# A change to a kernel

A Trainium2 kernel in raw Bass. Each change is traced through the code before it is run; then its result is given, and at the end why.

## The inputs

From the reference program:

~~~python
kernel_name = 'mk_adaln_d2_jaxref_r8_6cb7f1'
~~~

The reference program's inputs, by name, type and shape:

~~~text
L0_attn_x: float32 [8, 1024, 128]
L0_attn_time_decay: float32 [128]
L0_attn_time_first: float32 [128]
L0_attn_time_mix_k: float32 [128]
L0_attn_time_mix_v: float32 [128]
L0_attn_time_mix_r: float32 [128]
L0_attn_Wk: float32 [128, 128]
L0_attn_Wv: float32 [128, 128]
L0_attn_Wr: float32 [128, 128]
L0_attn_Wo: float32 [128, 128]
L0_ffn_centroids: float32 [8, 128]
L0_ffn_w1: float32 [8, 128, 512]
L0_ffn_b1: float32 [8, 512]
L0_ffn_w2: float32 [8, 512, 128]
L0_ffn_b2: float32 [8, 128]
L0_ffn_gamma: float32 [8, 128]
L0_ffn_beta: float32 [8, 128]
L0_c: float32 [8, 128]
L0_wmod: float32 [128, 768]
L1_attn_Wq: float32 [3, 128, 128]
L1_attn_bq: float32 [3, 128]
L1_attn_Wk: float32 [3, 128, 128]
L1_attn_bk: float32 [3, 128]
L1_attn_Wv: float32 [3, 128, 128]
L1_attn_bv: float32 [3, 128]
L1_attn_Wo: float32 [3, 128, 128]
L1_attn_bo: float32 [3, 128]
L1_attn_omega: float32 [3, 8, 4]
L1_attn_ln1_g: float32 [3, 128]
L1_attn_ln1_b: float32 [3, 128]
L1_attn_ln2_g: float32 [3, 128]
L1_attn_ln2_b: float32 [3, 128]
L1_attn_W1: float32 [3, 128, 512]
L1_attn_bf1: float32 [3, 512]
L1_attn_W2: float32 [3, 512, 128]
L1_attn_bf2: float32 [3, 128]
L1_ffn_tile_sigs: float32 [8, 32]
L1_ffn_W: float32 [8, 128, 128]
L1_ffn_b: float32 [8, 128]
L1_c: float32 [8, 128]
L1_wmod: float32 [128, 768]
~~~

## The kernel

This version passes the check below. Parts that the changes do not touch are left out, as marked.

~~~python
from contextlib import ExitStack
import numpy as np
import concourse.bass as bass
from concourse import mybir
F32 = mybir.dt.float32
I32 = mybir.dt.int32
U32 = mybir.dt.uint32
ALU = mybir.AluOpType
ACT = mybir.ActivationFunctionType
AX = mybir.AxisListType.X
P = 128
NB, SEQ, D = 8, 1024, 128
CPB = SEQ // P
NCHUNK = NB * CPB
GC = 4
G = GC * P
# ... lines 17 to 20 left out
FT = FF // P
SA, CA, GA, SB, CB, GB = range(6)
# ... lines 23 to 25 left out
HQ = 4
# ... lines 27 to 39 left out
PT, DPOS = 8, 32
# ... lines 41 to 76 left out
def position_code():
# ... lines 78 to 84 left out
class Steps:
    def __init__(self, eng, sem, per_step):
        self.eng, self.sem, self.per_step, self.base, self.k = eng, sem, per_step, 0, 0
    def begin(self, step, before=0):
        self.base, self.k = step * self.per_step + before, 0
    def mark(self, ins):
        ins.then_inc(self.sem, 1)
        self.k += 1
    def wait(self):
        self.eng.wait_ge(self.sem, self.base + self.k)
    def done(self, ins):
        self.mark(ins)
        self.wait()
    def end(self):
        assert self.k == self.per_step, (self.k, self.per_step)
class Mem:
    def __init__(self, nc, ctx):
        self.nc, self.ctx = nc, ctx
    def sb(self, name, shape, dt=F32):
        return self.ctx.enter_context(self.nc.sbuf_tensor(name, shape, dt))
    def sem(self, name):
        return self.ctx.enter_context(self.nc.semaphore(name))
def modulation(k, block, row, batch):
    return k.mod[:, block, :, :].rearrange("p r b -> p (r b)")[:, bass.ds(batch + row * NB, 1)]
def cst(k, name):
    return k.const[:, slice(*CONST[name])]
class Kept:
    pass
def row_of(ap, n=GC):
    return ap.unsqueeze(1).to_broadcast([P, n, D])
def setup(nc, k, ins):
    with ExitStack() as ctx:
        m = Mem(nc, ctx)
        squares = m.sb("squares", [P, 4, D])
        tiles_w = m.sb("tiles_w", [P, PT, D])
        wmod = [m.sb(f"wmod{i}", [P, 6 * D]) for i in range(2)]
        cT = m.sb("cT", [P, 2, NB])
        ce = m.sb("ce", [P, 2, NB])
        cd = m.sb("cd", [P, 2, NB])
        silu = m.sb("silu", [P, 2, NB])
        mix = m.sb("mix", [P, 3])
        unmix = m.sb("unmix", [P, 3])
# ... lines 127 to 132 stand in the diff
        gate_sign = m.sb("gate_sign", [P, G])
        gate_size = m.sb("gate_size", [P, G])
        small = m.sem("small_loaded")
        big = m.sem("big_loaded")
# ... lines 137 to 142 stand in the diff
        n_small, n_big, n_late = [0], [0], [0]
        rows = [(0, GA, k.ga0), (0, GB, k.gb0), (1, CA, k.ca1), (1, SA, k.sa1), (1, GA, k.ga1), (1, GB, k.gb1)]
        with nc.Block() as block:
            @block.sync
            def _(sp):
                def load(dst, src):
                    sp.dma_start(dst, src).then_inc(small, 16)
                    n_small[0] += 16
                load(k.const[:], ins["constants"])
                for i in range(2):
                    load(cT[:, i, :], ins[f"L{i}_c"].rearrange("b k -> k b"))
                    load(wmod[i][:], ins[f"L{i}_wmod"])
                for i, name in enumerate(("Wk", "Wv", "Wr", "Wo")):
                    load(squares[:, i, :], ins[f"L0_attn_{name}"])
                for i, name in enumerate(("k", "v", "r")):
                    load(mix[:, i:i + 1], ins[f"L0_attn_time_mix_{name}"].unsqueeze(1))
                load(decay[:], ins["L0_attn_time_decay"].unsqueeze(1))
# ... lines 160 to 165 stand in the diff
                for b in range(NB):
                    sp.dma_start(k.x[:, b * CPB:(b + 1) * CPB, :],
                                 ins["L0_attn_x"][b].rearrange("(c p) d -> p c d", p=P)).then_inc(big, 16)
                    n_big[0] += 16
            @block.scalar
            def _(act):
                def load(dst, src):
                    act.dma_start(dst, src).then_inc(late, 16)
                    n_late[0] += 16
                for i, name in enumerate(("Wq", "Wk", "Wv", "Wo")):
                    load(k.w4[:, i, :, :], ins[f"L1_attn_{name}"].rearrange("l c d -> c l d"))
                load(k.w1[:], ins["L1_attn_W1"].rearrange("l c f -> c l f"))
                load(k.w2[:], ins["L1_attn_W2"].rearrange("l (t f) d -> f (l t) d", f=P).rearrange("f (l t) d -> f l t d", l=L))
                load(k.bf1[:], ins["L1_attn_bf1"].rearrange("l (t f) -> f (l t)", f=P).rearrange("f (l t) -> f l t", l=L))
# ... lines 180 to 185 left out
                nc.scalar.activation(ce[:], cT[:], ACT.Exp, scale=-1.0).then_inc(exps, 1)
                nc.scalar.activation(edecay[:], decay[:], ACT.Exp).then_inc(exps, 1)
            @block.vector
            def _(dve):
                st = Steps(dve, own, 0)
                dve.wait_ge(small, n_small[0])
                dve.wait_ge(exps, 2)
                st.mark(nc.vector.memset(k.zero[:], 0.0))
                st.done(nc.vector.tensor_scalar(cd[:], ce[:], 1.0, None, ALU.add))
                st.done(nc.vector.reciprocal(cd[:], cd[:]))
                nc.vector.tensor_tensor(silu[:], cd[:], cT[:], ALU.mult).then_inc(silu_ready, 1)
                st.mark(nc.vector.tensor_scalar(k.w[:], edecay[:], -1.0, None, ALU.mult))
                st.done(nc.vector.tensor_scalar(unmix[:], mix[:], -1.0, 1.0, ALU.mult, ALU.add))
                st.done(nc.vector.tensor_tensor(k.uw[:], k.first[:], k.w[:], ALU.add))
# ... lines 200 to 212 stand in the diff
                    st.mark(nc.vector.tensor_scalar(k.mixed[:, 1, i, :], k.ps[0][:, i * D:(i + 1) * D], unmix[:, i:i + 1], None, ALU.mult))
                nc.vector.tensor_copy(k.woT[:], k.ps[0][:, 3 * D:4 * D]).then_inc(emptied, 1)
                for j in range(2):
                    dve.wait_ge(filled, 2 + j)
                    nc.vector.tensor_copy(k.tilesT[:, 4 * j:4 * j + 4, :], k.ps[1 + j][:].rearrange("p (t o) -> p t o", o=D)).then_inc(emptied, 1)
                dve.wait_ge(filled, 4)
                nc.vector.tensor_copy(k.mod[:].rearrange("p l r b -> p (l r b)"), k.ps[3][:, 0:2 * 6 * NB]).then_inc(emptied, 1)
                dve.wait_ge(emptied, 4)
                for i in range(2):
                    for r in (CA, CB):
                        st.mark(nc.vector.tensor_scalar(k.mod[:, i, r, :], k.mod[:, i, r, :], 1.0, None, ALU.add))
                j = 4
                for _, r, dst in rows:
                    for half in range(2):
# ... lines 227 to 229 left out
                        if r in (GA, GB):
                            st.wait()
# ... lines 232 to 243 left out
            def _(pe):
                pe.wait_ge(small, n_small[0])
                ident = cst(k, "ident")
                for i in range(4):
                    last = nc.tensor.transpose(k.ps[0][:, i * D:(i + 1) * D], squares[:, i, :], ident)
                last.then_inc(filled, 1)
                for j in range(2):
# ... lines 251 to 262 stand in the diff
                        if j >= 8:
                            pe.wait_ge(emptied, j - 7)
                        for b in range(4):
                            last = nc.tensor.matmul(k.ps[j % 8][:, b * D:(b + 1) * D],
                                                    silu[:, i, 4 * half + b:4 * half + b + 1].to_broadcast([P, P]),
                                                    wmod[i][:, r * D:(r + 1) * D], start=True, stop=True)
# ... lines 269 to 274 left out
def statistics(nc, x_of, stats, mv, n=GC):
    for c in range(n):
        nc.vector.bn_stats(stats[:, c, :], x_of(c))
    nc.vector.drain()
    for c in range(n):
        last = nc.vector.bn_aggr(mv[:, c, :], stats[:, c, :])
    return last
def inverse_deviation(nc, st, k, rstd, mv, n=GC):
    st.done(nc.gpsimd.tensor_tensor(rstd[:], mv[:, :, 1], cst(k, "eps")[:, 0:n], ALU.add))
    return nc.gpsimd.tensor_tensor(rstd[:], rstd[:], cst(k, "minus_half")[:, 0:n], ALU.pow)
def normalise(nc, x_of, mv, rstd, xn):
    for c in range(GC):
        last = nc.vector.tensor_scalar(xn[:, c, :], x_of(c), mv[:, c, 0:1], rstd[:, c:c + 1], ALU.subtract, ALU.mult)
    return last
def load_experts(nc, sp, k, ins, loaded):
# ... lines 290 to 298 left out
    for dst, src in pieces:
        sp.dma_start(dst, src).then_inc(loaded, 16)
    sp.wait_ge(loaded, 16 * len(pieces))
def mixer(nc, k, ins):
    with ExitStack() as ctx:
        m = Mem(nc, ctx)
        two = range(2)
        xn = [m.sb(f"mx_xn{s}", [P, GC, D]) for s in two]
        stats = [m.sb(f"mx_stats{s}", [P, GC, 6]) for s in two]
        mv = [m.sb(f"mx_mv{s}", [P, GC, 2]) for s in two]
        rstd = [m.sb(f"mx_rstd{s}", [P, GC]) for s in two]
        hT = [m.sb(f"mx_hT{s}", [P, 1 + G]) for s in two]
# ... lines 311 to 321 left out
        shift = [m.sb(f"mx_shift{s}", [P, GC]) for s in two]
        upd = [m.sb(f"mx_upd{s}", [P, GC, D]) for s in two]
        (stats_ready, rstd_ready, xn_ready, xT_ready, hT_ready, kvr_ready, diff_ready, er_ready, ex_ready, scans_done, den_ready, inverse_ready,
         rw_ready, out_ready, upd_ready, x_done) = (m.sem("mx_" + n) for n in (
             "stats_ready", "rstd_ready", "xn_ready", "xT_ready", "hT_ready", "kvr_ready", "diff_ready", "er_ready", "ex_ready", "scans_done",
             "den_ready", "inverse_ready", "rw_ready", "out_ready", "upd_ready", "x_done"))
        loaded = m.sem("experts_loaded")
        vec_steps = m.sem("mx_vector_steps")
        act_steps = m.sem("mx_scalar_steps")
        pool_steps = m.sem("mx_pool_steps")
        A, K, V, R = range(4)
        bank = lambda s, i: k.ps[4 * s + i]
# ... lines 334 to 342 left out
        first = [Group(s, 0, 0) for s in two]
        with nc.Block() as block:
# ... lines 345 to 348 left out
            def _(dve):
                st = Steps(dve, vec_steps, HALVES * 2 * (2 + 3 + 3))
                def input_statistics(g):
                    statistics(nc, lambda c: k.x[:, bass.ds(g.chunk + c, 1), :].squeeze(1), stats[g.s], mv[g.s]).then_inc(stats_ready, 1)
                def exponents(g):
# ... lines 354 to 361 left out
                    nc.vector.scalar_tensor_tensor(diff[s][:], pp[s][:, 0:G], k.first[:, 0:1], bank(s, K)[:],
                                                   ALU.subtract, ALU.subtract).then_inc(diff_ready, 1)
# ... lines 364 to 391 left out
                with dve.Fori(0, PAIRS) as it:
                    st.begin(it, before)
                    for now, then in groups(it):
                        if now[0].half > 0:
                            dve.wait_ge(x_done, now[0].count)
# ... lines 397 to 404 left out
                        for g in now:
                            dve.wait_ge(out_ready, g.count + 1)
                            nc.vector.tensor_tensor(upd[g.s][:], bank(g.s, A)[:].rearrange("p (c d) -> p c d", d=D),
                                                    row_of(k.ga0[:, bass.ds(g.batch, 1), :].squeeze(1)), ALU.mult).then_inc(upd_ready, 1)
                    st.end()
            @block.scalar
            def _(act):
                st = Steps(act, act_steps, HALVES * 2 * (1 + 1))
                def front(pair):
# ... lines 414 to 416 left out
                    for g in pair:
                        act.wait_ge(rstd_ready, g.count + 1)
                        for c in range(GC):
                            last = nc.scalar.activation(xn[g.s][:, c, :], k.x[:, bass.ds(g.chunk + c, 1), :].squeeze(1), ACT.Identity,
                                                        bias=shift[g.s][:, c:c + 1], scale=rstd[g.s][:, c:c + 1])
                        last.then_inc(xn_ready, 1)
                    st.wait()
                    for g in pair:
                        s = g.s
                        act.wait_ge(xT_ready, g.count + 1)
                        nc.scalar.activation(hT[s][:, 1:1 + G], bank(s, A)[:], ACT.Identity,
                                             bias=modulation(k, 0, SA, g.batch), scale=modulation(k, 0, CA, g.batch)).then_inc(hT_ready, 1)
                    for g in pair:
# ... lines 430 to 433 left out
                        nc.scalar.activation(er[s][:], bank(s, R)[:], ACT.Exp, scale=-1.0).then_inc(er_ready, 1)
# ... lines 435 to 439 left out
                        nc.scalar.activation(ex[s][:], ex[s][:], ACT.Exp, scale=-1.0).then_inc(ex_ready, 1)
# ... lines 441 to 448 left out
            def _(pool):
                st = Steps(pool, pool_steps, HALVES * 2 * (3 + 3))
                def deviations(pair):
                    for g in pair:
                        s = g.s
                        pool.wait_ge(stats_ready, g.count + 1)
                        st.mark(nc.gpsimd.tensor_tensor(shift[s][:], mv[s][:, :, 0], cst(k, "minus_one")[:, 0:GC], ALU.mult))
                        st.done(inverse_deviation(nc, st, k, rstd[s], mv[s]))
                        nc.gpsimd.tensor_tensor(shift[s][:], shift[s][:], rstd[s][:], ALU.mult).then_inc(rstd_ready, 1)
# ... lines 458 to 466 left out
                with pool.Fori(0, PAIRS) as it:
                    st.begin(it, before)
                    for now, then in groups(it):
# ... lines 470 to 475 left out
                        for g in now:
                            x4 = k.x[:, bass.ds(g.chunk, GC), :]
                            pool.wait_ge(upd_ready, g.count + 1)
                            nc.gpsimd.tensor_tensor(x4, x4, upd[g.s][:], ALU.add).then_inc(x_done, 1)
                    st.end()
            @block.tensor
            def _(pe):
                def transposed(g):
                    pe.wait_ge(xn_ready, g.count + 1)
                    for c in range(GC):
                        last = nc.tensor.transpose(bank(g.s, A)[:, c * P:(c + 1) * P], xn[g.s][:, c, :], cst(k, "ident"))
                    last.then_inc(xT_ready, 1)
                def projections(g):
                    s = g.s
                    pe.wait_ge(hT_ready, g.count + 1)
# ... lines 491 to 513 left out
def experts(nc, k):
    with ExitStack() as ctx:
        m = Mem(nc, ctx)
        two = range(2)
        each = lambda name, shape, n=2, dt=F32: [m.sb(f"ex_{name}{i}", shape, dt) for i in range(n)]
# ... lines 519 to 522 left out
        xn, fT = each("xn", [P, GC, D]), each("fT", [P, G])
        stats, mv, rstd, shift = (m.sb(f"ex_{n}", [P, CPB] + w) for n, w in (("stats", [6]), ("mv", [2]), ("rstd", []), ("shift", [])))
# ... lines 525 to 530 left out
        posf, found, nothing = m.sb("ex_posf", [P, CPB]), each("found", [P, CPB], dt=U32), m.sb("ex_nothing", [P, CPB], U32)
# ... lines 532 to 545 left out
        past, before = (t[:, 0:TABLE * E].rearrange("p (t e) -> p t e", e=E) for t in (xs_all, y_all))
# ... lines 547 to 551 left out
        s_ = lambda name: m.sem("ex_" + name)
# ... lines 553 to 557 left out
        (w1_ready, tT_ready, tT_taken, h_ready, hid_act, hid_vec, y_sum, y_ready) = (
            s_(n) for n in ("w1_ready", "tT_ready", "tT_taken", "h_ready", "hid_scalar", "hid_vector", "y_sum", "y_ready"))
# ... lines 560 to 565 left out
        vec_route, vec_tiles, pool_route, pool_steps = s_("vector_route"), s_("vector_tiles"), s_("pool_route"), s_("pool_steps")
        bank = lambda s, i: k.ps[4 * s + i]
        A, B, C, N = range(4)
        by_chunk = lambda ap: ap.rearrange("p (c e) -> p c e", e=E)
        x_at = lambda c: k.x[:, bass.ds(c, 1), :].squeeze(1)
        LAST = NB - 1
        class Experts:
            def __init__(self, eng, name, n):
                self.eng, self.regs = eng, [eng.alloc_register(f"ex_{name}{i}") for i in range(n)]
            def load(self, first):
                self.eng.load(self.regs, tile_at[0:1, AT_E, bass.ds(first, len(self.regs))])
                return [self.eng.snap(r, min_val=0, max_val=E - 1) for r in self.regs]
        SPLIT = 6
        def batches(eng):
            with eng.Fori(0, NB // 2 - 1) as it:
                yield it * 2, it * 2 + 1, it * 2 + 2, 0
                yield it * 2 + 1, it * 2 + 2, it * 2 + 3, 1
            yield LAST - 1, LAST, None, 0
            yield LAST, None, None, 1
        with nc.Block() as block:
            @block.vector
            def _(dve):
# ... lines 588 to 596 left out
                def input_statistics(b):
                    statistics(nc, lambda c: x_at(b * CPB + c), stats, mv, CPB).then_inc(stats_ready, 1)
# ... lines 599 to 608 left out
                    st.done(nc.vector.tensor_tensor(ranked[:], ranked[:], cst(k, "rank8").unsqueeze(1).to_broadcast([P, CPB, E]), ALU.mult))
# ... lines 610 to 664 left out
                def result(n, e, q):
                    dve.wait_ge(y_room, n + 1)
                    nc.vector.tensor_copy(place[q][:], xs[q][:, NUMBER:NUMBER + 1])
                    dve.wait_ge(y_sum, n + 1)
                    st.done(nc.vector.tensor_tensor(yb[q], k.ps[6 + q % 2][:, 0:D], k.eb2[:].rearrange("p e d -> p (e d)")[:, bass.ds(e * D, D)], ALU.add))
                    nc.vector.tensor_scalar(yb[q], yb[q], xs[q][:, ALPHA:ALPHA + 1], None, ALU.mult).then_inc(y_ready, 1)
# ... lines 671 to 676 left out
                first = st.k
# ... lines 678 to 699 left out
            def _(pool):
                st = Steps(pool, pool_route, 0)
                def deviations(v, r, sh, seen, ready, b):
                    pool.wait_ge(seen, b + 1)
                    st.mark(nc.gpsimd.tensor_tensor(sh[:], v[:, :, 0], cst(k, "minus_one"), ALU.mult))
                    st.done(inverse_deviation(nc, st, k, r, v, CPB))
                    nc.gpsimd.tensor_tensor(sh[:], sh[:], r[:], ALU.mult).then_inc(ready, 1)
# ... lines 707 to 711 left out
                first = st.k
# ... lines 713 to 758 left out
            def _(act):
                def normalised(b):
                    act.wait_ge(rstd_ready, b + 1)
                    for c in range(CPB):
                        s, j = divmod(c, GC)
                        last = nc.scalar.activation(xn[s][:, j, :], x_at(b * CPB + c), ACT.Identity, bias=shift[:, c:c + 1], scale=rstd[:, c:c + 1])
                        if j == GC - 1:
                            last.then_inc(xn_ready, 1)
                def modulated(b):
                    act.wait_ge(xT_ready, b * 2 + 2)
                    for s in two:
                        nc.scalar.activation(fT[s][:], bank(s, A)[:], ACT.Identity,
                                             bias=modulation(k, 0, SB, b), scale=modulation(k, 0, CB, b)).then_inc(fT_ready, 1)
# ... lines 772 to 780 left out
                for b, after, then, i in batches(act):
# ... lines 782 to 786 left out
                    for c in range(CPB):
                        last = nc.scalar.activation(rows[i][:, c, 0:D], feats[:, bass.ds(b * CPB + c, 1), :].squeeze(1), ACT.Identity,
                                                    bias=fshift[:, c:c + 1], scale=frstd[:, c:c + 1])
# ... lines 790 to 795 left out
                def scaled_rows(n, at, i):
                    act.wait_ge(tT_ready, n + 1)
                    nc.scalar.activation(xsT[i][:], k.ps[4 + i][:, 0:P], ACT.Identity, bias=k.ebeta[:, bass.ds(at, 1)],
                                         scale=k.egamma[:, bass.ds(at, 1)]).then_inc(tT_taken, 1)
# ... lines 800 to 803 left out
                with act.Fori(0, TILES // TQ) as it:
                    e = experts_of.load(it * TQ)
                    for q in range(TQ):
                        n = it * TQ + q
                        act.wait_ge(h_ready, n + 1)
                        for t in range(FT - 1):
                            last = nc.scalar.activation(hidT[q % 2][:, t, :], k.ps[q % 2][:, t * P:(t + 1) * P], ACT.Relu,
                                                        bias=k.eb1[:, bass.ds(e[q] * FT + t, 1)])
# ... lines 812 to 814 left out
            def _(pe):
                ident = cst(k, "ident")
                def transposed(b):
                    for s in two:
                        pe.wait_ge(xn_ready, b * 2 + s + 1)
                        for c in range(GC):
                            last = nc.tensor.transpose(bank(s, A)[:, c * P:(c + 1) * P], xn[s][:, c, :], ident)
                        last.then_inc(xT_ready, 1)
# ... lines 823 to 839 left out
                    nc.tensor.matmul(bank(0, N)[:, 0:CPB * E], cst(k, "before"), flat, start=True, stop=True)
# ... lines 841 to 874 left out
            def _(sp):
# ... lines 876 to 886 left out
                def load(n, q):
                    at = sp.value_load(tile_at[0:1, AT_ROW, bass.ds(n, 1)], min_val=0, max_val=E * REGION + (NULLS - 1) * P)
                    sp.dma_start(xs[q], sorted_x[bass.ds(at, P), :]).then_inc(xs_loaded[q], 16)
# ... lines 890 to 906 left out
def attention(nc, k):
    with ExitStack() as ctx:
        m = Mem(nc, ctx)
        two = range(2)
        each = lambda name, shape: [m.sb(f"at_{name}{s}", shape) for s in two]
        xn = each("xn", [P, GC, D])
# ... lines 913 to 921 left out
        stats = each("stats", [P, GC, 6])
        mv = each("mv", [P, GC, 2])
        rstd = each("rstd", [P, GC])
        shift = each("shift", [P, GC])
# ... lines 926 to 937 left out
        attT, hT = sqq, qf
        hidden = qa
        hres = xn
        s_ = lambda name: m.sem("at_" + name)
# ... lines 942 to 950 left out
        vec_steps, pool_steps = m.sem("at_vector_steps"), m.sem("at_pool_steps")
        bank = lambda s, i: k.psum[:, (4 * s + i) * G:(4 * s + i + 1) * G]
# ... lines 953 to 965 left out
        def after(h, it, hf):
# ... lines 967 to 976 left out
        with nc.Block() as block:
            @block.vector
            def _(dve):
                st = Steps(dve, vec_steps, VEC_STEPS)
                x_at = lambda h: lambda c: k.x[:, bass.ds(h.chunk + c, 1), :].squeeze(1)
# ... lines 982 to 986 left out
                def slot(a, f, then=None):
# ... lines 988 to 1005 left out
                    for b in range(HQ):
                        q = slice(b * SUB, (b + 1) * SUB)
                        bias = k.rows[q, RBV, l, :].rearrange("p (a b d) -> p a b d", a=HQ, b=HQ)[:, :, b, :]
# ... lines 1009 to 1043 left out
                    if f and f.l == L - 1:
# ... lines 1045 to 1047 left out
                        x4 = k.x[:, bass.ds(f.chunk, GC), :]
# ... lines 1049 to 1076 left out
            def _(act):
                def slot(a, f, then):
                    s, n, l = a.s, a.count, a.l
                    gain, bias = ((modulation(k, 1, CA, a.batch), modulation(k, 1, SA, a.batch)) if l == 0 else
                                  (col(G2, l - 1), col(B2, l - 1)))
                    act.wait_ge(xT_ready, n + 1)
                    nc.scalar.activation(xT[s], bank(s, 0), ACT.Identity, bias=bias, scale=gain).then_inc(xT_taken, 1)
                    if f:
                        act.wait_ge(attT_ready, f.count + 1)
                        nc.scalar.activation(attT[f.s], bank(f.s, 0), ACT.Copy).then_inc(attT_taken, 1)
                    if l == 0 and f:
                        act.wait_ge(res_free, a.turn - 1)
                    for at, b, ready, taken, x, sq in ((0, BK, k_ready, ks_ready, ks[s], sqk[s]), (1, BQ, q_ready, qs_ready, qs[s], sqq[s])):
                        act.wait_ge(ready, n + 1)
                        nc.scalar.activation(x[:], bank(s, at), ACT.Identity, bias=col(b, l), scale=SCALE)
                        nc.scalar.activation(sq, bank(s, at), ACT.Square, bias=col(b, l), scale=SCALE).then_inc(taken, 1)
# ... lines 1093 to 1098 left out
                    if f:
                        act.wait_ge(hT_ready, f.count + 1)
                        nc.scalar.activation(hT[f.s][:], bank(f.s, 2), ACT.Identity, bias=col(B1, f.l), scale=col(G1, f.l)).then_inc(hT_taken, 1)
# ... lines 1102 to 1104 left out
                    for i in range(2):
                        act.wait_ge(kt_ready, n * 2 + i + 1)
                        nc.scalar.activation(kt[s][:, 8 * i:8 * i + 8, :].rearrange("p j f -> p (j f)"), pair(s, 1 - i), ACT.Copy).then_inc(kt_taken, 1)
                    if f:
                        for t in range(FT):
                            act.wait_ge(hid_ready, f.count * FT + t + 1)
                            nc.scalar.activation(hidden[f.s][:, t, :], bank(f.s, t), ACT.Relu, bias=k.bf1[:, f.l, t:t + 1]).then_inc(hid_taken, 1)
                    act.wait_ge(state_ready, n + 1)
                    nc.scalar.activation(carry[l][s][:], state[s][:, :, NSUB], ACT.Copy).then_inc(carry_ready, 1)
# ... lines 1114 to 1126 left out
            def _(pool):
                st = Steps(pool, pool_steps, POOL_STEPS)
                def mod_deviation(h):
                    pool.wait_ge(mod_stats, h.turn + 1)
                    inverse_deviation(nc, st, k, xrstd[h.s], xmv[h.s]).then_inc(mod_rstd, 1)
                def slot(a, f, then=None):
                    s, n, l = a.s, a.count, a.l
                    gain, bias = ((row_of(k.ca1[:, bass.ds(a.batch, 1), :].squeeze(1)), row_of(k.sa1[:, bass.ds(a.batch, 1), :].squeeze(1))) if l == 0 else
# ... lines 1135 to 1139 left out
                    if f:
                        s, n, l = f.s, f.count, f.l
                        pool.wait_ge(stats1, n + 1)
                        inverse_deviation(nc, st, k, rstd[s], mv[s]).then_inc(rstd1, 1)
# ... lines 1144 to 1150 left out
                        st.mark(nc.gpsimd.tensor_tensor(shift[s][:], mv[s][:, :, 0], cst(k, "minus_one")[:, 0:GC], ALU.mult))
                        st.done(inverse_deviation(nc, st, k, rstd[s], mv[s]))
                        nc.gpsimd.tensor_tensor(shift[s][:], shift[s][:], rstd[s][:], ALU.mult).then_inc(rstd2, 1)
# ... lines 1154 to 1168 left out
            def _(pe):
                ident = cst(k, "ident")
                mm = nc.tensor.matmul
                VFIRST = 5
                def transposed_input(h):
# ... lines 1174 to 1177 left out
                    last.then_inc(xT_ready, 1)
                def features(s, l, i, x, sq):
                    mm(bank(s, i), k.omega[:, l, :], x, start=True, stop=False)
                    mm(bank(s, i), cst(k, "half"), sq, start=False, stop=True).then_inc(feat_ready, 1)
# ... lines 1182 to 1198 left out
                def scores(s, n, i):
# ... lines 1200 to 1203 left out
                    last.then_inc(score_ready, 1)
# ... lines 1205 to 1218 left out
                def slot(a, f, then):
# ... lines 1220 to 1239 left out
                    if f:
# ... lines 1241 to 1243 left out
                        last.then_inc(hT_ready, 1)
                    pe.wait_ge(kexp_ready, n + 1)
                    keys(s, 0, range(4, 8))
                    if f:
                        pe.wait_ge(hT_taken, f.count + 1)
                        for t in range(FT):
                            mm(bank(f.s, t), k.w1[:, f.l, t * P:(t + 1) * P], hT[f.s][:], start=True, stop=True).then_inc(hid_ready, 1)
# ... lines 1251 to 1267 left out
                    transposed_input(then)
# ... lines 1269 to 1273 left out
                with pe.Fori(0, PAIRS) as it:
                    with pe.Fori(0, HALVES) as hf:
                        for a, f, then in slots(it, hf):
                            slot(a, f, then)
VEC_STEPS = 2 * (L * (1 + 2 + 2) + 1)
POOL_STEPS = 2 * (1 + L * (2 + 1 + 2 + 3) + 1)
def tiles(nc, k, ins, out):
# ... lines 1281 to 1413 stand in the diff
        ctx.enter_context(nc.allow_non_contiguous_dma(reason="small parameters that are loaded one channel to a partition"))
        m = Mem(nc, ctx)
        k.psum = ctx.enter_context(nc.psum_tensor("psum", [P, 8 * G], F32))
        k.ps = [k.psum[:, i * G:(i + 1) * G] for i in range(8)]
        k.const = m.sb("const", [P, NCONST])
        k.zero = m.sb("zero", [P, 1])
        k.x = m.sb("x", [P, NCHUNK, D])
        k.mod = m.sb("mod", [P, 2, 6, NB])
        k.ca1, k.sa1, k.ga1, k.gb1 = (m.sb(f"{r}1_rows", [P, NB, D]) for r in ("ca", "sa", "ga", "gb"))
        k.w4 = m.sb("attn_w", [P, 4, L, D])
        k.w1 = m.sb("attn_w1", [P, L, FF])
        k.w2 = m.sb("attn_w2", [P, L, FT, D])
        k.bf1 = m.sb("attn_bf1", [P, L, FT])
        k.cols = m.sb("attn_cols", [P, 6, L])
        k.rows = m.sb("attn_rows", [P, 7, L, D])
# ... lines 1429 to 1435 stand in the diff
            k.ew1 = m0.sb("expert_w1", [P, E, FF])
            k.ew2 = m0.sb("expert_w2", [P, E, FT, D])
            k.eb1 = m0.sb("expert_b1", [P, E * FT])
            k.eb2 = m0.sb("expert_b2", [P, E, D])
            k.egamma, k.ebeta, k.centroids = (m0.sb(r, [P, E]) for r in ("expert_gamma", "expert_beta", "centroids"))
            with ExitStack() as mixing:
                m1 = Mem(nc, mixing)
                k.ga0 = m1.sb("ga0_rows", [P, NB, D])
                k.mixed = m1.sb("mixed", [P, 2, 3, D])
                k.woT = m1.sb("woT", [P, D])
                k.w, k.uw, k.nuw, k.first = (m1.sb(r, [P, 1]) for r in ("w", "uw", "nuw", "first"))
# ... lines 1447 to 1455 left out
        else:
            stored = m.sem("stored")
            with nc.Block() as block:
                @block.sync
                def _(sp):
                    for b in range(NB):
                        sp.dma_start(out[b].rearrange("(c p) d -> p c d", p=P), k.x[:, b * CPB:(b + 1) * CPB, :]).then_inc(stored, 16)
                    sp.wait_ge(stored, 16 * NB)
def kernel(**inputs):
# ... lines 1465 to 1470 left out
    ins = {n: nc.dram_tensor(f"in_{n}", a.shape, mybir.dt.from_np(a.dtype), kind="ExternalInput").ap() for n, a in arrays.items()}
# ... lines 1472 to 1475 left out
~~~

## The check

Each version is built for the chip and then run in the instruction-level simulator with its race detector on. The run must end, and the outputs must be finite and agree with the reference within bounds. A version can fail by a data race, a semaphore race, a deadlock, NaN or inf, wrong values, a read of memory that it has not written, or a refusal by the build. The simulator fills memory that was never written with NaN and refuses most reads of bytes that still belong to an earlier tile.

## Change 1, to the kernel above

~~~diff
--- before.py
+++ after.py
@@ -127,6 +127,9 @@
         decay = m.sb("decay", [P, 1])
         edecay = m.sb("edecay", [P, 1])
         omega_rep = m.sb("omega_rep", [P, L, M // 2])
+        code = m.sb("position_code", [DPOS, SEQ])
+        sgn = m.sb("sgn", [DPOS, PT])
+        best = m.sb("best", [P, CPB])
         sgn_pos = m.sb("sgn_pos", [DPOS, PT])
         sgn_neg = m.sb("sgn_neg", [DPOS, PT])
         sigs = m.sb("sigs", [DPOS, PT])
@@ -137,6 +140,9 @@
         late = m.sem("late_loaded")
         exps = m.sem("setup_exps")
         silu_ready = m.sem("silu_ready")
+        sgn_ready = m.sem("sgn_ready")
+        score_ready = m.sem("score_ready")
+        score_taken = m.sem("score_taken")
         filled = m.sem("setup_filled")
         emptied = m.sem("setup_emptied")
         own = m.sem("setup_vector_steps")
@@ -160,6 +166,7 @@
                 load(k.first[:], ins["L0_attn_time_first"].unsqueeze(1))
                 load(tiles_w[:], ins["L1_ffn_W"].rearrange("t o d -> o t d"))
                 load(sigs[:], ins["L1_ffn_tile_sigs"].rearrange("t p -> p t"))
+                load(code[:], ins["position_code"])
                 for l in range(L):
                     for h in range(HEADS):
                         load(omega_rep[h * DH:(h + 1) * DH, l, :], ins["L1_attn_omega"][l])
@@ -200,13 +207,22 @@
                 st.mark(nc.vector.tensor_scalar(k.nuw[:], k.uw[:], -1.0, None, ALU.mult))
                 st.mark(nc.vector.tensor_scalar(sgn_pos[:], sigs[:], 0.0, None, ALU.is_gt))
                 st.done(nc.vector.tensor_scalar(sgn_neg[:], sigs[:], 0.0, None, ALU.is_lt))
-                st.mark(nc.vector.tensor_tensor(k.sgn[:], sgn_pos[:], sgn_neg[:], ALU.subtract))
+                nc.vector.tensor_tensor(sgn[:], sgn_pos[:], sgn_neg[:], ALU.subtract).then_inc(sgn_ready, 1)
                 for l in range(L):
                     for s in range(2):
                         st.mark(nc.vector.tensor_tensor(
                             k.omega[:, l, :].rearrange("p (h m) -> p h m", m=M)[:, :, s * 4:s * 4 + 4],
                             omega_rep[:, l, :].unsqueeze(1).to_broadcast([P, HEADS, M // 2]),
                             cst(k, "sign").rearrange("p (h m) -> p h m", m=M)[:, :, s * 4:s * 4 + 4], ALU.mult))
+                each = best[:].unsqueeze(2).to_broadcast([P, CPB, PT])
+                dve.wait_ge(score_ready, 1)
+                nc.vector.tensor_copy(k.choice[:], k.ps[7][:, 0:CPB * PT].rearrange("p (c t) -> p c t", t=PT)).then_inc(score_taken, 1)
+                dve.wait_ge(score_taken, 1)
+                st.done(nc.vector.tensor_reduce(best[:], k.choice[:], AX, ALU.max))
+                st.done(nc.vector.tensor_tensor(k.choice[:], k.choice[:], each, ALU.is_ge))
+                st.done(nc.vector.tensor_tensor(k.choice[:], k.choice[:], cst(k, "rank8").unsqueeze(1).to_broadcast([P, CPB, PT]), ALU.mult))
+                st.done(nc.vector.tensor_reduce(best[:], k.choice[:], AX, ALU.max))
+                st.done(nc.vector.tensor_tensor(k.choice[:], k.choice[:], each, ALU.is_equal))
                 dve.wait_ge(filled, 1)
                 for i in range(3):
                     st.mark(nc.vector.tensor_scalar(k.mixed[:, 0, i, :], k.ps[0][:, i * D:(i + 1) * D], mix[:, i:i + 1], None, ALU.mult))
@@ -251,12 +267,17 @@
                     for i in range(4):
                         last = nc.tensor.transpose(k.ps[1 + j][:, i * D:(i + 1) * D], tiles_w[:, 4 * j + i, :], ident)
                     last.then_inc(filled, 1)
+                pe.wait_ge(sgn_ready, 1)
+                for c in range(CPB):
+                    last = nc.tensor.matmul(k.ps[7][:, c * PT:(c + 1) * PT], code[:, c * P:(c + 1) * P], sgn[:], start=True, stop=True)
+                last.then_inc(score_ready, 1)
                 pe.wait_ge(silu_ready, 1)
                 for i in range(2):
                     for r in range(6):
                         at = (i * 6 + r) * NB
                         last = nc.tensor.matmul(k.ps[3][:, at:at + NB], wmod[i][:, r * D:(r + 1) * D], silu[:, i, :], start=True, stop=True)
                 last.then_inc(filled, 1)
+                pe.wait_ge(score_taken, 1)
                 j = 4
                 for i, r, _ in rows:
                     for half in range(2):
@@ -1281,133 +1302,172 @@
     with ExitStack() as ctx:
         m = Mem(nc, ctx)
         two = range(2)
-        NCH = SEQ // P
-        pe_sb = m.sb("ti_code", [DPOS, SEQ])
-        scores = m.sb("ti_scores", [P, NCH, PT])
-        best = m.sb("ti_best", [P, NCH])
-        choiceT = m.sb("ti_choiceT", [PT, SEQ])
+        each = lambda name, shape: [m.sb(f"ti_{name}{s}", shape) for s in two]
+        choiceT = m.sb("ti_choiceT", [P, SEQ])
         mask = m.sb("ti_mask", [P, PT, SEQ])
-        xn = [m.sb(f"ti_xn{s}", [P, GC, D]) for s in two]
-        hT = [m.sb(f"ti_hT{s}", [P, G]) for s in two]
-        masked = [m.sb(f"ti_masked{s}", [P, PT, G]) for s in two]
-        upd = [m.sb(f"ti_upd{s}", [P, GC, D]) for s in two]
-        stats = [m.sb(f"ti_stats{s}", [P, GC, 6]) for s in two]
-        mv = [m.sb(f"ti_mv{s}", [P, GC, 2]) for s in two]
-        rstd = [m.sb(f"ti_rstd{s}", [P, GC]) for s in two]
+        bias = m.sb("ti_bias", [P, CPB, D])
+        xn, hT, masked, upd = each("xn", [P, GC, D]), each("hT", [P, G]), each("masked", [P, PT, G]), each("upd", [P, GC, D])
+        stats, mv, rstd, shift = (m.sb(f"ti_{n}", [P, CPB] + w) for n, w in (("stats", [6]), ("mv", [2]), ("rstd", []), ("shift", [])))
         s_ = lambda name: m.sem("ti_" + name)
-        (code_loaded, score_ready, choice_ready, choiceT_ready, choiceT_taken, mask_ready, mask_taken, stats_ready, rstd_ready, xn_ready,
-         xT_ready, hT_ready, masked_v, masked_g, y_ready, upd_ready, x_done, stored) = (s_(n) for n in (
-             "code_loaded", "score_ready", "choice_ready", "choiceT_ready", "choiceT_taken", "mask_ready", "mask_taken", "stats_ready", "rstd_ready",
-             "xn_ready", "xT_ready", "hT_ready", "masked_vector", "masked_pool", "y_ready", "upd_ready", "x_done", "stored"))
-        vec_choice, pool_steps = s_("vector_choice"), s_("pool_steps")
+        (zeroed, choiceT_ready, choiceT_taken, mask_ready, mask_taken, bias_ready, stats_ready, rstd_ready, xn_ready, xT_ready, hT_ready,
+         masked_v, masked_g, y_ready, upd_ready, x_done, stored) = (s_(n) for n in (
+             "zeroed", "choiceT_ready", "choiceT_taken", "mask_ready", "mask_taken", "bias_ready", "stats_ready", "rstd_ready", "xn_ready",
+             "xT_ready", "hT_ready", "masked_vector", "masked_pool", "y_ready", "upd_ready", "x_done", "stored"))
+        vec_steps, pool_steps = s_("vector_steps"), s_("pool_steps")
         bank = lambda s, i: k.ps[4 * s + i]
         A, B = range(2)
-        steps_of = lambda it, s: it * 2 + s
+        MASK_BANKS = (2, 3, 6, 7)
         x_at = lambda c: k.x[:, bass.ds(c, 1), :].squeeze(1)
+        x_group = lambda b, s: k.x[:, bass.ds(b * CPB + s * GC, GC), :]
         VT = 6
+        def batches(eng):
+            with eng.Fori(0, NB - 2) as b:
+                yield b, b + 1, b + 2
+            yield NB - 2, NB - 1, None
+            yield NB - 1, None, None
         with nc.Block() as block:
             @block.sync
             def _(sp):
-                sp.dma_start(pe_sb[:], ins["position_code"]).then_inc(code_loaded, 16)
                 out_c = out.rearrange("b (c p) d -> p (b c) d", p=P)
-                with sp.Fori(0, NB) as it:
+                with sp.Fori(0, NB) as b:
                     for s in two:
-                        c0 = it * CPB + s * GC
-                        sp.wait_ge(x_done, steps_of(it, s) + 1)
-                        sp.dma_start(out_c[:, bass.ds(c0, GC), :], k.x[:, bass.ds(c0, GC), :]).then_inc(stored, 16)
+                        sp.wait_ge(x_done, b * 2 + s + 1)
+                        sp.dma_start(out_c[:, bass.ds(b * CPB + s * GC, GC), :], x_group(b, s)).then_inc(stored, 16)
                 sp.wait_ge(stored, 16 * GROUPS)
             @block.vector
             def _(dve):
-                st = Steps(dve, vec_choice, 0)
-                each = best[:].unsqueeze(2).to_broadcast([P, NCH, PT])
-                dve.wait_ge(score_ready, 1)
-                st.done(nc.vector.tensor_copy(scores[:], k.ps[0][:, 0:NCH * PT].rearrange("p (c t) -> p c t", t=PT)))
-                st.done(nc.vector.tensor_reduce(best[:], scores[:], AX, ALU.max))
-                st.done(nc.vector.tensor_tensor(scores[:], scores[:], each, ALU.is_ge))
-                st.done(nc.vector.tensor_tensor(scores[:], scores[:], cst(k, "rank8").unsqueeze(1).to_broadcast([P, NCH, PT]), ALU.mult))
-                st.done(nc.vector.tensor_reduce(best[:], scores[:], AX, ALU.max))
-                nc.vector.tensor_tensor(scores[:], scores[:], each, ALU.is_equal).then_inc(choice_ready, 1)
-                for i in range(2):
+                st = Steps(dve, vec_steps, 2)
+                def input_statistics(b):
+                    statistics(nc, lambda c: x_at(b * CPB + c), stats, mv, CPB).then_inc(stats_ready, 1)
+                def masks(b, s):
+                    dve.wait_ge(hT_ready, b * 2 + s + 1)
+                    nc.vector.tensor_tensor(masked[s][:, 0:VT, :], hT[s][:].unsqueeze(1).to_broadcast([P, VT, G]),
+                                            mask[:, 0:VT, s * G:(s + 1) * G], ALU.mult).then_inc(masked_v, 1)
+                def result(b, s):
+                    dve.wait_ge(y_ready, b * 2 + s + 1)
+                    st.done(nc.vector.tensor_tensor(upd[s][:], bank(s, B)[:].rearrange("p (c d) -> p c d", d=D), bias[:, s * GC:(s + 1) * GC, :], ALU.add))
+                    nc.vector.tensor_tensor(upd[s][:], upd[s][:], row_of(k.gb1[:, bass.ds(b, 1), :].squeeze(1)), ALU.mult).then_inc(upd_ready, 1)
+                nc.vector.memset(choiceT[:], 0.0).then_inc(zeroed, 1)
+                input_statistics(0)
+                dve.wait_ge(zeroed, 1)
+                for i in two:
                     dve.wait_ge(choiceT_ready, i + 1)
-                    nc.vector.tensor_copy(choiceT[:, i * G:(i + 1) * G], k.ps[1 + i][0:PT, :]).then_inc(choiceT_taken, 1)
-                with dve.Fori(0, NB) as it:
+                    nc.vector.tensor_copy(choiceT[0:PT, i * G:(i + 1) * G], bank(i, B)[0:PT, :]).then_inc(choiceT_taken, 1)
+                dve.wait_ge(rstd_ready, 1)
+                input_statistics(1)
+                for i in two:
+                    dve.wait_ge(bias_ready, i + 1)
+                    st.mark(nc.vector.tensor_copy(bias[:, i * GC:(i + 1) * GC, :], bank(i, B)[:].rearrange("p (c d) -> p c d", d=D)))
+                dve.wait_ge(mask_taken, 2 * PT)
+                st.wait()
+                for s in two:
+                    masks(0, s)
+                first = st.k
+                for b, after, then in batches(dve):
+                    st.begin(b, first)
+                    if then is not None:
+                        dve.wait_ge(rstd_ready, b + 2)
+                        input_statistics(then)
                     for s in two:
-                        statistics(nc, lambda c: x_at(it * CPB + s * GC + c), stats[s], mv[s]).then_inc(stats_ready, 1)
-                    for s in two:
-                        dve.wait_ge(rstd_ready, steps_of(it, s) + 1)
-                        normalise(nc, lambda c: x_at(it * CPB + s * GC + c), mv[s], rstd[s], xn[s]).then_inc(xn_ready, 1)
-                    for s in two:
-                        dve.wait_ge(hT_ready, steps_of(it, s) + 1)
-                        dve.wait_ge(mask_taken, 2 * PT)
-                        nc.vector.tensor_tensor(masked[s][:, 0:VT, :], hT[s][:].unsqueeze(1).to_broadcast([P, VT, G]),
-                                                mask[:, 0:VT, s * G:(s + 1) * G], ALU.mult).then_inc(masked_v, 1)
-                    for s in two:
-                        dve.wait_ge(y_ready, steps_of(it, s) + 1)
-                        nc.vector.tensor_tensor(upd[s][:], bank(s, B)[:].rearrange("p (c d) -> p c d", d=D),
-                                                row_of(k.gb1[:, bass.ds(it, 1), :].squeeze(1)), ALU.mult).then_inc(upd_ready, 1)
+                        result(b, s)
+                        if after is not None:
+                            masks(after, s)
+                    st.end()
             @block.scalar
             def _(act):
+                def normalised(b):
+                    act.wait_ge(rstd_ready, b + 1)
+                    for c in range(CPB):
+                        s, j = divmod(c, GC)
+                        last = nc.scalar.activation(xn[s][:, j, :], x_at(b * CPB + c), ACT.Identity, bias=shift[:, c:c + 1], scale=rstd[:, c:c + 1])
+                        if j == GC - 1:
+                            last.then_inc(xn_ready, 1)
+                def modulated(b):
+                    act.wait_ge(xT_ready, b * 2 + 2)
+                    for s in two:
+                        nc.scalar.activation(hT[s][:], bank(s, A)[:], ACT.Identity,
+                                             bias=modulation(k, 1, SB, b), scale=modulation(k, 1, CB, b)).then_inc(hT_ready, 1)
+                normalised(0)
                 for j in range(2 * PT):
                     act.wait_ge(mask_ready, j + 1)
-                    nc.scalar.activation(mask[:, j // 2, (j % 2) * G:(j % 2 + 1) * G], k.ps[3 + j % 5][:], ACT.Copy).then_inc(mask_taken, 1)
-                with act.Fori(0, NB) as it:
-                    act.wait_ge(xT_ready, steps_of(it, 1) + 1)
-                    for s in two:
-                        nc.scalar.activation(hT[s][:], bank(s, A)[:], ACT.Identity,
-                                             bias=modulation(k, 1, SB, it), scale=modulation(k, 1, CB, it)).then_inc(hT_ready, 1)
+                    nc.scalar.activation(mask[:, j // 2, (j % 2) * G:(j % 2 + 1) * G], k.ps[MASK_BANKS[j % 4]][:], ACT.Copy).then_inc(mask_taken, 1)
+                modulated(0)
+                normalised(1)
+                for b, after, then in batches(act):
+                    if after is not None:
+                        act.wait_ge(masked_v, b * 2 + 2)
+                        act.wait_ge(masked_g, b * 2 + 2)
+                        modulated(after)
+                    if then is not None:
+                        normalised(then)
             @block.gpsimd
             def _(pool):
-                st = Steps(pool, pool_steps, 2)
+                st = Steps(pool, pool_steps, 3)
+                def deviations(b):
+                    pool.wait_ge(stats_ready, b + 1)
+                    st.mark(nc.gpsimd.tensor_tensor(shift[:], mv[:, :, 0], cst(k, "minus_one"), ALU.mult))
+                    st.done(inverse_deviation(nc, st, k, rstd, mv, CPB))
+                    nc.gpsimd.tensor_tensor(shift[:], shift[:], rstd[:], ALU.mult).then_inc(rstd_ready, 1)
+                def masks(b, s):
+                    pool.wait_ge(hT_ready, b * 2 + s + 1)
+                    nc.gpsimd.tensor_tensor(masked[s][:, VT:PT, :], hT[s][:].unsqueeze(1).to_broadcast([P, PT - VT, G]),
+                                            mask[:, VT:PT, s * G:(s + 1) * G], ALU.mult).then_inc(masked_g, 1)
+                deviations(0)
+                pool.wait_ge(xn_ready, 2)
+                deviations(1)
                 pool.wait_ge(mask_taken, 2 * PT)
-                with pool.Fori(0, NB) as it:
-                    st.begin(it)
+                for s in two:
+                    masks(0, s)
+                first = st.k
+                for b, after, then in batches(pool):
+                    st.begin(b, first)
+                    if then is not None:
+                        pool.wait_ge(xn_ready, b * 2 + 4)
+                        deviations(then)
                     for s in two:
-                        pool.wait_ge(stats_ready, steps_of(it, s) + 1)
-                        inverse_deviation(nc, st, k, rstd[s], mv[s]).then_inc(rstd_ready, 1)
-                    for s in two:
-                        pool.wait_ge(hT_ready, steps_of(it, s) + 1)
-                        nc.gpsimd.tensor_tensor(masked[s][:, VT:PT, :], hT[s][:].unsqueeze(1).to_broadcast([P, PT - VT, G]),
-                                                mask[:, VT:PT, s * G:(s + 1) * G], ALU.mult).then_inc(masked_g, 1)
-                    for s in two:
-                        x4 = k.x[:, bass.ds(it * CPB + s * GC, GC), :]
-                        pool.wait_ge(upd_ready, steps_of(it, s) + 1)
-                        nc.gpsimd.tensor_tensor(x4, x4, upd[s][:], ALU.add).then_inc(x_done, 1)
-                    st.end()
+                        pool.wait_ge(upd_ready, b * 2 + s + 1)
+                        nc.gpsimd.tensor_tensor(x_group(b, s), x_group(b, s), upd[s][:], ALU.add).then_inc(x_done, 1)
+                        if after is not None:
+                            masks(after, s)
             @block.tensor
             def _(pe):
                 ident = cst(k, "ident")
-                pe.wait_ge(code_loaded, 16)
-                for c in range(NCH):
-                    last = nc.tensor.matmul(k.ps[0][:, c * PT:(c + 1) * PT], pe_sb[:, c * P:(c + 1) * P], k.sgn[:], start=True, stop=True)
-                last.then_inc(score_ready, 1)
-                pe.wait_ge(choice_ready, 1)
-                for i in range(2):
+                def transposed(b):
+                    for s in two:
+                        pe.wait_ge(xn_ready, b * 2 + s + 1)
+                        for c in range(GC):
+                            last = nc.tensor.transpose(bank(s, A)[:, c * P:(c + 1) * P], xn[s][:, c, :], ident)
+                        last.then_inc(xT_ready, 1)
+                def products(b, s):
+                    pe.wait_ge(masked_v, b * 2 + s + 1)
+                    pe.wait_ge(masked_g, b * 2 + s + 1)
                     for c in range(GC):
-                        last = nc.tensor.transpose(k.ps[1 + i][0:PT, c * P:(c + 1) * P], scores[:, i * GC + c, :], ident)
+                        for t in range(PT):
+                            last = nc.tensor.matmul(bank(s, B)[:, c * D:(c + 1) * D], masked[s][:, t, c * P:(c + 1) * P], k.tilesT[:, t, :],
+                                                    start=(t == 0), stop=(t == PT - 1))
+                    last.then_inc(y_ready, 1)
+                for i in two:
+                    for c in range(GC):
+                        last = nc.tensor.transpose(bank(i, B)[0:PT, c * P:(c + 1) * P], k.choice[:, i * GC + c, :], ident)
                     last.then_inc(choiceT_ready, 1)
                 pe.wait_ge(choiceT_taken, 2)
                 for j in range(2 * PT):
-                    if j >= 5:
-                        pe.wait_ge(mask_taken, j - 4)
+                    if j >= 4:
+                        pe.wait_ge(mask_taken, j - 3)
                     t, i = divmod(j, 2)
-                    nc.tensor.matmul(k.ps[3 + j % 5][:], ident[0:PT, t:t + 1].to_broadcast([PT, P]), choiceT[:, i * G:(i + 1) * G],
+                    nc.tensor.matmul(k.ps[MASK_BANKS[j % 4]][:], ident[:, t:t + 1].to_broadcast([P, P]), choiceT[:, i * G:(i + 1) * G],
                                      start=True, stop=True).then_inc(mask_ready, 1)
-                pe.wait_ge(mask_taken, 2 * PT)
-                with pe.Fori(0, NB) as it:
-                    for s in two:
-                        pe.wait_ge(xn_ready, steps_of(it, s) + 1)
-                        for c in range(GC):
-                            last = nc.tensor.transpose(bank(s, A)[:, c * P:(c + 1) * P], xn[s][:, c, :], ident)
-                        last.then_inc(xT_ready, 1)
-                    for s in two:
-                        pe.wait_ge(masked_v, steps_of(it, s) + 1)
-                        pe.wait_ge(masked_g, steps_of(it, s) + 1)
-                        for c in range(GC):
-                            o = bank(s, B)[:, c * D:(c + 1) * D]
-                            for t in range(PT):
-                                nc.tensor.matmul(o, masked[s][:, t, c * P:(c + 1) * P], k.tilesT[:, t, :], start=(t == 0), stop=False)
-                            last = nc.tensor.matmul(o, choiceT[:, (s * GC + c) * P:(s * GC + c + 1) * P], k.tile_b[:], start=False, stop=True)
-                        last.then_inc(y_ready, 1)
+                for i in two:
+                    for c in range(GC):
+                        last = nc.tensor.matmul(bank(i, B)[:, c * D:(c + 1) * D], choiceT[0:PT, (i * GC + c) * P:(i * GC + c + 1) * P], k.tile_b[:],
+                                                start=True, stop=True)
+                    last.then_inc(bias_ready, 1)
+                transposed(0)
+                for b, after, then in batches(pe):
+                    products(b, 0)
+                    if after is not None:
+                        transposed(after)
+                    products(b, 1)
 def build(nc, ins, out, parts=("mixer", "experts", "attention", "tiles")):
     with ExitStack() as ctx:
         k = Kept()
@@ -1429,7 +1489,7 @@
         k.omega = m.sb("omega", [P, L, P])
         k.tilesT = m.sb("tilesT", [P, PT, D])
         k.tile_b = m.sb("tile_b", [PT, D])
-        k.sgn = m.sb("sgn", [DPOS, PT])
+        k.choice = m.sb("choice", [P, CPB, PT])
         with ExitStack() as first:
             m0 = Mem(nc, first)
             k.gb0 = m0.sb("gb0_rows", [P, NB, D])
~~~

### Trace

1. The hunks in order.
   - Setup allocations: `code` [32,1024], `sgn` [32,8], `best` [128,8], and semaphores `sgn_ready`, `score_ready`, `score_taken`.
   - Setup loads: one more `load(code[:], ...)` on `small`.
   - Setup vector: `sgn` replaces `k.sgn`; the choice is computed from `k.ps[7]` into `k.choice`.
   - Setup tensor: eight score matmuls into ps[7], and a wait on `score_taken` before the row loop.
   - `tiles`: rewritten as a software pipeline. `stats`, `mv`, `rstd` and `shift` are single copies; a zeroed full-height `choiceT` and a `bias` tile are new; mask banks are 2, 3, 6, 7.
   - `build`: `k.choice` [128,8,8] replaces `k.sgn`.

2. Setup: is `code` loaded before its matmul? `load` adds 16 to `n_small[0]`, and the sync body is traced before `dve.wait_ge(small, n_small[0])` and `pe.wait_ge(small, n_small[0])`, so both waits include it. The matmul has lhsT [32,128], rhs [32,8] and output [128,8]: legal shapes, 64 columns of one bank, each a single start/stop group. A later `start=True` clears written bits but leaves data, as the Trainium skill's PSUM page states, so earlier columns survive.

3. Setup ordering. The vector engine waits for `sgn_pos` and `sgn_neg` through `st.done`, then increments `sgn_ready`. PE waits on it after its first three `filled` increments, so nothing PE needs is held behind it. The vector engine waits on `score_ready` before `filled`, and PE gives `score_ready` without needing `emptied`. No cycle. The removed `st.mark` on the sign lowers `st.k` consistently, since `own` is counted by the same object.
   ps[7] is next written at j=7 of the row loop, after `pe.wait_ge(score_taken, 1)`, which the copy out of ps[7] increments. Every later step on `k.choice` and `best` is a `st.done`; the first is preceded by `dve.wait_ge(score_taken, 1)`. The is_ge / rank8 / max / is_equal chain is the removed one under a new name.

4. Space. Setup holds squares 2 KiB, tiles_w 4, wmod 6, gates 4 and now code 4, about 20 KiB plus small pieces. The mixer, on the same base, holds xn, hT, upd, er, diff and pp at about 4 KiB each and ex at about 16 KiB, so setup does not set the peak. The lasting growth is 256 − 32 = 224 bytes; the total cannot be formed. In `tiles`, `bias` (4 KiB) takes the place of `pe_sb` (4 KiB).

5. `tiles` prologue, PE. Transposes of `k.choice` chunks [128,8] go to ps[1] and ps[5], partitions 0:8. The vector engine copies them into `choiceT[0:PT]` after `dve.wait_ge(zeroed, 1)`, so the memset is ordered first. PE waits `choiceT_taken` 2. Can the K=128 mask matmul read unwritten rows? Rows 8 to 127 were zeroed by `memset(choiceT[:], 0.0)`, and column t of `ident` selects row t, so the value is choiceT[t].
   Banks: j=0..3 use 2, 3, 6, 7. j=4 waits `mask_taken` 1, which frees bank 2; j=15 waits 12, which frees j=11's bank 7. Correct.

6. Bias. PE writes ps[1], then ps[5], after `choiceT_taken` 2, so the old reads are finished. The vector engine copies each after `bias_ready` i+1, while PE is on the other bank. Could `products(0, 0)` overwrite ps[1] before the copy? It waits `masked_v` 1, which comes from `masks(0,0)`, issued after `st.wait()` at count 2. Closed. `products` no longer accumulates tile_b; `result` adds `bias` with one PSUM operand, then multiplies by gb1 after `st.done`. The algebra matches the old version.

7. Prologue deadlock? Vector: stats(0), copies, `rstd_ready` 1, stats(1), `bias_ready`, `mask_taken` 16, `hT_ready`. Pool: deviations(0), `xn_ready` 2, deviations(1), `mask_taken` 16. Scalar: normalised(0), 16 mask copies, modulated(0), normalised(1). PE: choice transposes, masks, bias, transposed(0). Scalar's first wait needs deviations(0), which needs only stats(0). PE's masks need vector copies issued before any wait on rstd. `xT_ready` 2 needs xn 2, already given. It runs through.

8. Single-copy statistics. stats(b+2) overwrites `mv` after `rstd_ready` b+2, meaning deviations(b+1) finished; both its `mv` readers are covered by `st.done` before the increment. deviations(b+2) overwrites `rstd` and `shift` after `xn_ready` 2b+4, meaning normalised(b+1) finished. At b=0 the values are 2 and 4; at b=5 they are 7 and 14, from deviations(6) and normalised(6). They fit.

9. Step counters. Vector: first=2, base 2b+2, two `st.done` per batch, so the `st.end()` assertion holds. Pool: three marks per deviations, first=6, base 3b+6 for b=0..5; at b=6 and 7 there is no deviation and no `end`. No mismatch.

10. Buffer reuse in the loop, trip b.
   - hT: modulated(b+1) waits `masked_v` and `masked_g` 2b+2, so both readers are done.
   - xn: normalised(b+2) follows modulated(b+1), which waited `xT_ready` 2b+4.
   - Bank A, s=1: does transposed(b+1) overwrite it while modulated(b) still reads? products(b,0) proves only hT 2b+1. But transposed(b+1) waits `xn_ready` 2b+3, given by normalised(b+1), which scalar queues after modulated(b). The PSUM page calls the ScalarE queue strict FIFO, so that increment follows the read.
   - Bank B: products(b+1,s) waits `masked_v` from masks(b+1,s), issued after result(b,s)'s `st.done`.
   - masked: vector rewrites it after `y_ready` 2b+s+1; pool after `upd_ready` 2b+s+1, which follows that.
   - upd: result(b+1,s) writes while pool add(b,s) might be reading? Pool issues masks(b+1,s) after that add, and result needs `y_ready`, which needs that `masked_g`. The GPSIMD page has each core take N+1 only after its own share of N, and completion needs all eight, so the add is over.

11. Loop progress at b=0: transposed(1) needs xn 3 and 4 from the prologue; masks(1,0) needs modulated(1), which needs masks(0) and transposed(1). products(0,1) follows transposed(1). No cycle. Last trips: at b=6 no statistics; transposed(7) waits 15 and 16 from normalised(7), issued at b=5; b=7 only finishes. `x_done` reaches 16 and the stores wait 2b+s+1.

12. Operands: pool touches only SBUF; `bank(s, B)` is read by vector, `bank(s, A)` by scalar. `k.sgn` has no printed user left. `modulation(k, 1, SB, 7)` with an integer gives a valid slice.

13. Weighing: no fault was found. The riskiest access is transposed(b+1) writing bank(1, A), closed by `pe.wait_ge(xn_ready, b * 2 + s + 1)` through scalar's queue order; next is the reuse of `upd`, closed through `masked_g`. The remaining doubt is the unseen space total and how strictly the detector treats such transitive orders. The forecast is a pass.

Verdict before the run: it passes the check (chance of passing: 90 in 100).

### Result

The version passed the check.

## Why change 1 passed

A near version failed with a data race:

~~~text
PsumBankConflict: PSUM bank conflict (core 0): PE WRITE(psum) and the earlier DVE READ(psum) both use PSUM bank 7, partitions 0-31, and nothing orders them: the earlier instruction is DVE instruction #18 and engine PE is only synchronized with DVE instructions through #11.
Prior Instruction I-178 : DVE TensorCopy wait:S[score_ready]>=1 out=[dt.float32@choice_set:[[64, 128], [1, 64]]] in=[dt.float32@psum_set+3584:[[4096, 128], [1, 64]]]  update:S[setup_vector_steps]++1
[cut]
~~~

From that version to this one:

~~~diff
--- before.py
+++ after.py
@@ -143,4 +143,5 @@
         sgn_ready = m.sem("sgn_ready")
         score_ready = m.sem("score_ready")
+        score_taken = m.sem("score_taken")
         filled = m.sem("setup_filled")
         emptied = m.sem("setup_emptied")
@@ -216,5 +217,6 @@
                 each = best[:].unsqueeze(2).to_broadcast([P, CPB, PT])
                 dve.wait_ge(score_ready, 1)
-                st.done(nc.vector.tensor_copy(k.choice[:], k.ps[7][:, 0:CPB * PT].rearrange("p (c t) -> p c t", t=PT)))
+                nc.vector.tensor_copy(k.choice[:], k.ps[7][:, 0:CPB * PT].rearrange("p (c t) -> p c t", t=PT)).then_inc(score_taken, 1)
+                dve.wait_ge(score_taken, 1)
                 st.done(nc.vector.tensor_reduce(best[:], k.choice[:], AX, ALU.max))
                 st.done(nc.vector.tensor_tensor(k.choice[:], k.choice[:], each, ALU.is_ge))
@@ -276,4 +278,5 @@
                         last = nc.tensor.matmul(k.ps[3][:, at:at + NB], wmod[i][:, r * D:(r + 1) * D], silu[:, i, :], start=True, stop=True)
                 last.then_inc(filled, 1)
+                pe.wait_ge(score_taken, 1)
                 j = 4
                 for i, r, _ in rows:
~~~

The easiest place to break is bank 7 in setup. The new score matmuls fill `k.ps[7]`, and the vector engine copies it out. The row loop writes `k.ps[j % 8]` starting at `j = 4`, and its guard `if j >= 8:` only starts at j=8, so j=7 writes bank 7 with no `emptied` wait. What keeps it right is the copy's `.then_inc(score_taken, 1)` together with `pe.wait_ge(score_taken, 1)` before `j = 4`.

In the near version the copy was a plain `st.done`. Its only increment was `setup_vector_steps`, as the message prints for I-178, and no printed PE line waits on that semaphore. The message names the conflict: a PE write and the earlier DVE read of bank 7, with PE ordered only through DVE instruction #11 while the read is #18. Counting the printed vector instructions, #11 is likely the `sgn` subtraction that increments `sgn_ready`; the PE write is likely the j=7 row matmul, since the message does not name it.

The deciding rule comes from the message and from the Trainium skill's PSUM page: two engines must not touch one bank and quadrant unordered, and the page reports a hardware error with wrong data on trn2. The simulator's pass settles nothing about the chip.

The trace in hindsight. The forecast was right. Step 3 decided it: it found that bank 7 is next written at j=7, after `pe.wait_ge(score_taken, 1)`, which the copy increments. Step 13 ranked bank(1, A) and `upd` as the riskiest places, while the near version's run shows bank 7 failing when its wait is missing.

Step 4's mixer sizes for er, ex, diff and pp rest on left-out lines. The pass settles the open space total, since the build accepted it, and shows that the detector accepted the transitive orders of steps 8 and 10 in this run.

To carry over. When a change adds a use of a PSUM bank ahead of a loop that cycles through the banks, find the loop's first write to that bank and check that the writing engine is ordered after the bank's reader, for example by a wait on a semaphore the reader increments, since the loop's own guard may start later.
